# A change to a kernel

A Trainium2 kernel in Tile. Each change is traced through the code before it is run; then its result is given, and at the end why.

## The inputs

From the reference program:

~~~python
kernel_name = 'mk_seq_preln_d1_jaxref_r8_1b1e2f'
_drawn_inputs = setup_inputs
def setup_inputs(seed: int=0):
    np.random.seed(seed)
    _w = jnp.asarray
    def _L0_attn_setup():
        import jax, jax.numpy as jnp
        import numpy as np
        B, T, D = (2, 256, 128)
        H = 16
        HD = D // H
        key = jax.random.key(seed)
        ks = jax.random.split(key, 6)
        s = D ** (-0.5)
        x = jax.random.normal(ks[0], (B, T, D), dtype=jnp.float32)
        Wq = jax.random.normal(ks[1], (D, D), dtype=jnp.float32) * s
        Wk = jax.random.normal(ks[2], (D, D), dtype=jnp.float32) * s
        Wv = jax.random.normal(ks[3], (D, D), dtype=jnp.float32) * s
        Wo = jax.random.normal(ks[4], (D, D), dtype=jnp.float32) * s
        bo = jnp.zeros((D,), dtype=jnp.float32)
        return {'x': x, 'Wq': Wq, 'Wk': Wk, 'Wv': Wv, 'Wo': Wo, 'bo': bo}
    _L0_attn_in = _L0_attn_setup()
    def _L0_ffn_setup():
        import jax, jax.numpy as jnp
        import numpy as np
        TEMPERATURE = 1.0
        TOPK = 2
        key = jax.random.key(seed)
        ks = jax.random.split(key, 6)
        S, B, H, F, E = (256, 4, 128, 512, 8)
        x = jax.random.normal(ks[0], (S, B, H), dtype=jnp.float32)
        gate_w = jax.random.normal(ks[1], (E, H), dtype=jnp.float32) * (1.0 / np.sqrt(H))
        w1 = jax.random.normal(ks[2], (E, H, F), dtype=jnp.float32) * (1.0 / np.sqrt(H))
        b1 = jnp.zeros((E, F), dtype=jnp.float32)
        w2 = jax.random.normal(ks[3], (E, F, H), dtype=jnp.float32) * (1.0 / np.sqrt(F))
        b2 = jnp.zeros((E, H), dtype=jnp.float32)
        return {'x': x, 'gate_w': gate_w, 'w1': w1, 'b1': b1, 'w2': w2, 'b2': b2}
    _L0_ffn_in = _L0_ffn_setup()
    _d = {'L0_attn_x': _L0_attn_in['x'], 'L0_attn_Wq': _L0_attn_in['Wq'], 'L0_attn_Wk': _L0_attn_in['Wk'], 'L0_attn_Wv': _L0_attn_in['Wv'], 'L0_attn_Wo': _L0_attn_in['Wo'], 'L0_attn_bo': _L0_attn_in['bo'], 'L0_ffn_gate_w': _L0_ffn_in['gate_w'], 'L0_ffn_w1': _L0_ffn_in['w1'], 'L0_ffn_b1': _L0_ffn_in['b1'], 'L0_ffn_w2': _L0_ffn_in['w2'], 'L0_ffn_b2': _L0_ffn_in['b2']}
    _x0 = _d['L0_attn_x']
    _d['L0_attn_x'] = jax.random.normal(jax.random.fold_in(jax.random.key(seed), 1), (8, 512, 128), dtype=_x0.dtype)
    del _x0
    return _d
def setup_inputs(seed=0):
    import zlib
    import numpy as np
    out = dict(_drawn_inputs(seed))
    spreads = {'L0_attn_bo': (0.0, 0.1), 'L0_ffn_b1': (0.0, 0.274), 'L0_ffn_b2': (0.0, 0.1)}
    factors = {}
    for name, (base, spread) in spreads.items():
        noise = np.random.default_rng([zlib.crc32(name.encode()), seed]).standard_normal(out[name].shape)
        drawn = base * np.exp(spread * noise) if base else spread * noise
        out[name] = jnp.asarray(drawn.astype(out[name].dtype))
    for name, factor in factors.items():
        out[name] = (out[name] * factor).astype(out[name].dtype)
    return out
~~~

## The kernel

This version passes the check below.

~~~python
from contextlib import ExitStack
import concourse.bass as bass
import concourse.tile as tile
from concourse import mybir
from concourse.bass import ts
from concourse.masks import make_identity, make_causal_mask
from concourse._compat import with_exitstack
F32 = mybir.dt.float32
F32R = mybir.dt.float32r
I32 = mybir.dt.int32
BF16 = mybir.dt.bfloat16
AF = mybir.ActivationFunctionType
ALU = mybir.AluOpType
AX = mybir.AxisListType
PSUM = bass.MemoryType.PSUM
DRAM = bass.MemoryType.DRAM
P = 128
EPS = 1e-5
NEG = -1e30
HIGH = -4096
@with_exitstack
def preln_attn_moe(ctx: ExitStack, tc: tile.TileContext, x, wq, wk, wv, wo, bo,
                   gate_w, w1, b1, w2, b2, out):
    nc = tc.nc
    B, T, D = x.shape
    E, _, F = w1.shape
    H, HD = 16, 8
    NT = T // P
    G, HG = 4, 4
    NP = H // 2
    FC = F // P
    SCALE = HD ** -0.5
    KS, KT = 62, 64
    LEAD = 0.65
    S_UNITS = (((3, 0),), ((0, 0), (2, P)), ((1, 0),))
    T_UNITS = (((0, 0),), ((1, 0), (3, 3 * P)), ((2, 0),))
    GROUPS = ((0, 1, 2, 3), (4, 5, 6), (7,))
    def tiles_of(n):
        return (2 * n * T + E * (P - 1)) // P
    MAXT = max(tiles_of(len(g)) for g in GROUPS)
    WB1, WB2 = 2 * F, 2 * F + FC
    WROW = WB2 + D
    const = ctx.enter_context(tc.tile_pool(name="const", bufs=1))
    work = ctx.enter_context(tc.tile_pool(name="work", bufs=2))
    small = ctx.enter_context(tc.tile_pool(name="small", bufs=2))
    dram = ctx.enter_context(tc.tile_pool(name="dram", bufs=2, space=DRAM))
    slots = ctx.enter_context(tc.tile_pool(name="slots", bufs=1, space=DRAM))
    ps_sc = ctx.enter_context(tc.tile_pool(name="ps_sc", bufs=2, space=PSUM))
    ps_mm = ctx.enter_context(tc.tile_pool(name="ps_mm", bufs=2, space=PSUM))
    ps_o = ctx.enter_context(tc.tile_pool(name="ps_o", bufs=1, space=PSUM))
    ps_y = ctx.enter_context(tc.tile_pool(name="ps_y", bufs=1, space=PSUM))
    def load_x(b):
        t = work.tile([P, NT, D], F32, tag="x", name=f"x_{b}", bufs=3)
        nc.sync.dma_start(out=t, in_=x[b].rearrange("(c p) d -> p c d", p=P))
        return t
    xt = {0: load_x(0)}
    def load_w(w, name):
        t = const.tile([P, D], F32, tag=name, name=name)
        nc.sync.dma_start(out=t, in_=w)
        return t
    wq_sb, wk_sb = load_w(wq, "wq_sb"), load_w(wk, "wk_sb")
    wv_sb, wo_sb = load_w(wv, "wv_sb"), load_w(wo, "wo_sb")
    bo_sb = const.tile([P, D], F32, tag="bo", name="bo_sb")
    nc.sync.dma_start(out=bo_sb, in_=bo.partition_broadcast(P))
    ident = const.tile([P, P], F32, tag="ident", name="ident")
    make_identity(nc, ident)
    ident_bf = const.tile([P, P], BF16, tag="identbf", name="ident_bf")
    nc.vector.tensor_copy(ident_bf, ident)
    mask = const.tile([P, P], F32, tag="mask", name="mask")
    make_causal_mask(nc, mask, mask_val=NEG)
    mask_bf = const.tile([P, 2, P], BF16, tag="maskbf", name="mask_bf")
    for k in range(2):
        nc.vector.tensor_copy(mask_bf[:, k, :], mask)
    mhalf = const.tile([P, NT], F32, tag="mhalf", name="mhalf")
    nc.gpsimd.memset(mhalf, -0.5)
    ones = const.tile([P, 32], F32, tag="ones", name="ones")
    nc.vector.memset(ones, 1.0)
    rev = const.tile([P, NT, E], F32, tag="rev", name="rev")
    q2_buf, k2_buf, va_buf = [], [], []
    def packed_buffers(k):
        q2 = const.tile([P, NP, T], F32R, tag=f"q2{k}", name=f"q2{k}")
        k2 = const.tile([P, NP, T], F32R, tag=f"k2{k}", name=f"k2{k}")
        nc.vector.memset(q2.bitcast(F32), 0.0)
        nc.gpsimd.memset(k2.bitcast(F32), 0.0)
        for u in range(2):
            nc.scalar.dma_start(
                out=k2[64 * u + KS : 64 * u + KT].bitcast(F32).rearrange(
                    "p n t -> p (n t)"
                ).rearrange("p (a r) -> p a r", r=32),
                in_=ones[0:2].unsqueeze(1).to_broadcast([2, NP * T // 32, 32]),
            )
        q2_buf.append(q2)
        k2_buf.append(k2)
        va = const.tile([P, NT, H, 32], F32, tag=f"va{k}", name=f"va{k}")
        nc.gpsimd.memset(va, 0.0)
        nc.gpsimd.memset(va[:, :, :, HD : HD + 1], 1.0)
        va_buf.append(va)
    packed_buffers(0)
    def mm_tile(name):
        return ps_mm.tile([P, T], F32, tag="mm", name=name)
    lower_bf = const.tile([P, P], BF16, tag="lowerbf", name="lower_bf")
    ones_bf = const.tile([P, P], BF16, tag="onesbf", name="ones_bf")
    number = const.tile([1, MAXT, E], F32, tag="number", name="number")
    zero = const.tile([P, D], F32, tag="zero", name="zero")
    gwT = const.tile([P, E], F32, tag="gwT", name="gwT")
    b1T = const.tile([P, E, FC], F32, tag="b1T", name="b1T")
    wrows = slots.tile([E, P, WROW], F32, tag="wrows", name="wrows")
    xs, ys = [], []
    for k, g in enumerate(GROUPS):
        n = tiles_of(len(g))
        xs.append(slots.tile([n * P, D], F32, tag=f"xs{k}", name=f"xs{k}"))
        ys.append(slots.tile([n * P, D], F32, tag=f"ys{k}", name=f"ys{k}"))
    def setup():
        yield -0.62
        packed_buffers(1)
        yield -0.5
        nc.gpsimd.memset(lower_bf, 1.0)
        nc.gpsimd.affine_select(
            out=lower_bf, in_=lower_bf, pattern=[[1, P]], compare_op=ALU.is_gt,
            fill=0.0, base=0, channel_multiplier=-1,
        )
        nc.gpsimd.memset(ones_bf, 1.0)
        nc.gpsimd.iota(
            number, pattern=[[1, MAXT], [0, E]], base=0, channel_multiplier=0,
            allow_small_or_imprecise_dtypes=True,
        )
        nc.gpsimd.memset(zero, 0.0)
        for e in range(E):
            nc.gpsimd.memset(rev[:, :, e : e + 1], float(E - e))
        gw_raw = const.tile([E, D], F32, tag="gwraw", name="gw_raw")
        nc.sync.dma_start(out=gw_raw, in_=gate_w)
        b1_raw = const.tile([E * FC, P], F32, tag="b1raw", name="b1_raw")
        nc.sync.dma_start(out=b1_raw, in_=b1.rearrange("e (c f) -> (e c) f", f=P))
        yield 0.4
        for dst, src, n in ((gwT, gw_raw, E), (b1T, b1_raw, E * FC)):
            pt = mm_tile(f"setup_{dst.name}")
            nc.tensor.transpose(pt[:, :n], src, ident[:n, :n])
            nc.vector.tensor_copy(
                dst if n == E else dst.rearrange("p e c -> p (e c)"), pt[:, :n]
            )
        yield 0.5
        nc.sync.dma_start(
            out=wrows[:, :, WB1:WB2].rearrange("e p c -> p e c"), in_=b1T
        )
        nc.sync.dma_start(
            out=wrows[:, :, WB2:].rearrange("e p h -> p e h"),
            in_=b2.partition_broadcast(P),
        )
        for e in range(E):
            yield 0.6 + 0.3 * e
            nc.sync.dma_start(out=wrows[e, :, 0:F], in_=w1[e])
            nc.sync.dma_start(
                out=wrows[e, :, F : 2 * F].rearrange("p (c h) -> p c h", c=FC),
                in_=w2[e].rearrange("(c p) h -> p c h", p=P),
            )
        for k in range(len(GROUPS)):
            yield 3.1 + 0.3 * k
            nc.sync.dma_start(
                out=xs[k].rearrange("(c p) d -> p c d", p=P),
                in_=zero.unsqueeze(1).to_broadcast([P, xs[k].shape[0] // P, D]),
            )
    def layernorm_T(src, name, t):
        stats = small.tile([P, NT, 6], F32, tag="stats", name=f"stats_{name}")
        mv = small.tile([P, NT, 2], F32, tag="mv", name=f"mv_{name}")
        for c in range(NT):
            nc.vector.bn_stats(stats[:, c, :], src[:, c, :])
            nc.vector.bn_aggr(mv[:, c, :], stats[:, c, :])
        rstd = small.tile([P, NT], F32, tag="rstd", name=f"rstd_{name}")
        ve = small.tile([P, NT], F32, tag="ve", name=f"ve_{name}")
        nc.vector.tensor_scalar(ve, mv[:, :, 1], EPS, None, ALU.add)
        nc.gpsimd.tensor_tensor(rstd, ve, mhalf, ALU.pow)
        yield t[0]
        xn = work.tile(
            [P, NT, D], F32, tag=f"xn{name[0]}", name=f"xn_{name}",
            bufs=1 if name[0] == "a" else 5,
        )
        for c in range(NT):
            nc.vector.tensor_scalar(
                xn[:, c, :], src[:, c, :], mv[:, c, 0:1], rstd[:, c : c + 1],
                ALU.subtract, ALU.mult,
            )
        yield t[1]
        pt = mm_tile(f"xnTp_{name}")
        for c in range(NT):
            nc.tensor.transpose(pt[:, ts(c, P)], xn[:, c, :], ident)
        xnT = work.tile([P, T], F32, tag=f"xnT{name[0]}", name=f"xnT_{name}", bufs=1)
        nc.scalar.copy(xnT, pt)
        return xn, xnT
    packed, shifted, attended, added = set(), set(), set(), set()
    def project():
        for b in range(B):
            yield b - 1.8
            if b > 0:
                xt[b] = load_x(b)
            yield b - 1.30
            _, xnT = yield from layernorm_T(xt[b], f"a{b}", (b - 1.27, b - 1.23))
            yield b - 1.20
            half = work.tile([P, 4, T], F32, tag="half", name=f"half_{b}", bufs=1)
            halves = dram.tile([4, P, T], F32, tag="halves", name=f"halves_{b}")
            for s, w in enumerate((wq_sb, wk_sb)):
                pq = mm_tile(f"pq_{b}_{s}")
                nc.tensor.matmul(pq, lhsT=w, rhs=xnT, start=True, stop=True)
                hi, lo = half[:, 2 * s, :], half[:, 2 * s + 1, :]
                nc.vector.tensor_scalar(
                    hi.bitcast(I32), pq.bitcast(I32), HIGH, None, ALU.bitwise_and
                )
                nc.vector.tensor_tensor(lo, pq, hi, ALU.subtract)
                yield b - 1.16 + 0.06 * s
                nc.sync.dma_start(
                    out=halves[2 * s : 2 * s + 2].rearrange("s p t -> p s t"),
                    in_=half[:, 2 * s : 2 * s + 2, :],
                )
            nc.gpsimd.tensor_tensor(
                xt[b], xt[b], bo_sb.unsqueeze(1).to_broadcast([P, NT, D]), ALU.add
            )
            assert b < 2 or (b - 2, G - 1, 2) in shifted
            yield b - 0.99
            assert b < 2 or (b - 2, G - 1) in attended
            for s, (dst, order) in enumerate(
                ((q2_buf[b % 2], (0, 0, 1, 1)), (k2_buf[b % 2], (0, 1, 0, 1)))
            ):
                for c, l in enumerate(order):
                    nc.sync.dma_start(
                        out=dst[c::8].bitcast(F32),
                        in_=halves[2 * s + l].rearrange("(n r) t -> r n t", n=NP),
                    )
            packed.add(b)
            yield b - 0.85
            assert b < 2 or b - 2 in added
            pv = mm_tile(f"pv_{b}")
            for c in range(NT):
                nc.tensor.matmul(
                    pv[:, ts(c, P)], lhsT=xnT[:, ts(c, P)], rhs=wv_sb, start=True,
                    stop=True,
                )
            nc.scalar.copy(
                va_buf[b % 2].rearrange("p c h r -> p (c h) r")[:, :, 0:HD],
                pv.rearrange("p (n d) -> p n d", d=HD),
            )
    def shifts():
        late = []
        def transposed(b, g, nh):
            pt = mm_tile(f"nmTp_{b}_{g}")
            nc.tensor.transpose(
                pt[:32, :P], nh.rearrange("p u n t l -> p (u n t l)"), ident
            )
            nmT = small.tile([32, P], F32, tag="nmT", name=f"nmT_{b}_{g}")
            nc.scalar.copy(nmT, pt[:32, :P])
            late.append(lambda: rows(b, g, nmT))
        def rows(b, g, nmT):
            for u in range(2):
                for l in range(2):
                    r = 64 * u + KS + l
                    nc.sync.dma_start(
                        out=q2_buf[b % 2][r : r + 1, 2 * g : 2 * g + 2].bitcast(F32),
                        in_=nmT[16 * u + l : 16 * u + 16 : 2],
                    )
            shifted.add((b, g, 2))
        for b in range(B):
            for g in range(G):
                t0 = b - LEAD + g / G
                yield t0
                assert b in packed
                q2, k2 = q2_buf[b % 2], k2_buf[b % 2]
                nm = small.tile([P, 2, 2, NT], F32, tag="nm", name=f"nm_{b}_{g}")
                for pr in range(2):
                    n = 2 * g + pr
                    for i, unit in enumerate(S_UNITS):
                        yield t0 + (3 * pr + i) / 24
                        ps = ps_sc.tile([P, 2, T], F32, tag="sc", name=f"s_{b}_{n}_{i}")
                        for u in range(2):
                            r = slice(64 * u, 64 * u + KS)
                            for t, at in unit:
                                W = (t + 1) * P
                                nc.tensor.matmul(
                                    ps[:, u, at : at + W], lhsT=q2[r, n, ts(t, P)],
                                    rhs=k2[r, n, :W], start=(at == 0), stop=False,
                                    skip_group_check=True,
                                )
                        m = len(unit)
                        for u in range(2):
                            if m == 1:
                                t, _ = unit[0]
                                dst = ps[:, u, ts(t, P)]
                            else:
                                dst = ps[:, u, :].rearrange(
                                    "p (a q) -> p a q", q=P
                                )[:, 0:4:3, :]
                            nc.tensor.matmul(
                                dst, lhsT=ident_bf,
                                rhs=mask_bf if m == 2 else mask_bf[:, 0, :],
                                start=False, stop=True, skip_group_check=True,
                            )
                        for t, at in unit:
                            nc.vector.tensor_reduce(
                                nm[:, :, pr, t],
                                ps[:, :, at : at + (t + 1) * P],
                                AX.X, ALU.max, negate=True,
                            )
                        if late:
                            late.pop(0)()
                nh = small.tile([P, 2, 2, NT, 2], F32, tag="nh", name=f"nh_{b}_{g}")
                nc.vector.tensor_scalar(
                    nh[:, :, :, :, 0].bitcast(I32), nm.bitcast(I32), HIGH, None,
                    ALU.bitwise_and,
                )
                nc.vector.tensor_tensor(
                    nh[:, :, :, :, 1], nm, nh[:, :, :, :, 0], ALU.subtract
                )
                late.append(lambda b=b, g=g, nh=nh: transposed(b, g, nh))
        while late:
            late.pop(0)()
            yield B - LEAD + 0.05
    x1, x1d = {}, {}
    def attend():
        products, late, on, po_of = [], [], {}, {}
        def go_on():
            ready = late[:1]
            del late[:1]
            if products:
                products.pop(0)()
            for step in ready:
                step()
        def product(b, g, pts, unit, first, last):
            va = va_buf[b % 2]
            if first:
                po_of[b, g] = ps_o.tile([P, T], F32, tag="po", name=f"po_{b}_{g}")
            po = po_of[b, g]
            for j, at in unit:
                for pr in range(2):
                    for u in range(2):
                        h = 2 * pr + u
                        nc.tensor.matmul(
                            po[32 * h : 32 * h + 32, j * P :],
                            lhsT=va[:, j, HG * g + h, :],
                            rhs=pts[pr][:, u, at : at + T - j * P],
                            start=(first and j == 0), stop=(last and j == 2),
                        )
            if last:
                ob = work.tile([P, T], F32, tag="ob", name=f"ob_{b}_{g}", bufs=1)
                nc.scalar.copy(ob, po)
                late.append(lambda: divide(b, ob, g))
                if g == G - 1:
                    added.add(b)
        def divide(b, ob, g):
            if g == 0:
                on[b] = work.tile([P, NT, D], F32, tag="on", name=f"on_{b}", bufs=1)
            pt = mm_tile(f"oqp_{b}_{g}")
            for t in range(NT):
                nc.tensor.transpose(pt[:, ts(t, P)], ob[:, ts(t, P)], ident)
            oq = pt.rearrange("p (k r) -> p k r", r=32)
            rd = small.tile([P, NT * HG], F32, tag="rd", name=f"rd_{b}_{g}")
            nc.vector.reciprocal(rd, oq[:, :, HD])
            nc.vector.tensor_tensor(
                on[b].rearrange("p t (g h d) -> p t g h d", g=G, h=HG)[:, :, g],
                pt.rearrange("p (t h r) -> p t h r", t=NT, h=HG)[:, :, :, 0:HD],
                rd.rearrange("p (t h) -> p t h", t=NT).unsqueeze(3).to_broadcast(
                    [P, NT, HG, HD]
                ),
                ALU.mult,
            )
            if g == G - 1:
                late.append(lambda: out_T(b))
        def out_T(b):
            pt = mm_tile(f"oTp_{b}")
            for t in range(NT):
                nc.tensor.transpose(pt[:, ts(t, P)], on[b][:, t, :], ident)
            oT = work.tile([P, T], F32, tag="oT", name=f"oT_{b}", bufs=1)
            nc.scalar.copy(oT, pt)
            late.append(lambda: out_project(b, oT))
        def out_project(b, oT):
            pp = mm_tile(f"pp_{b}")
            for t in range(NT):
                nc.tensor.matmul(
                    pp[:, ts(t, P)], lhsT=oT[:, ts(t, P)], rhs=wo_sb, start=True,
                    stop=True,
                )
            x1[b] = work.tile([P, NT, D], F32, tag="x1", name=f"x1_{b}")
            nc.vector.tensor_tensor(
                x1[b], pp.rearrange("p (c d) -> p c d", c=NT), xt[b], ALU.add
            )
        for b in range(B):
            for g in range(G):
                yield b + g / G
                assert (b, g, 2) in shifted
                q2, k2 = q2_buf[b % 2], k2_buf[b % 2]
                for i, unit in enumerate(T_UNITS):
                    pts = []
                    for pr in range(2):
                        yield b + g / G + (2 * i + pr + 0.5) / 24
                        n = 2 * g + pr
                        ps = ps_sc.tile([P, 2, T], F32, tag="sc", name=f"st_{b}_{n}_{i}")
                        for u in range(2):
                            r = slice(64 * u, 64 * u + KT)
                            for j, at in unit:
                                nc.tensor.matmul(
                                    ps[:, u, at : at + T - j * P],
                                    lhsT=k2[r, n, ts(j, P)], rhs=q2[r, n, j * P :],
                                    start=(at == 0), stop=True, skip_group_check=True,
                                )
                        W = sum(T - j * P for j, _ in unit)
                        pt = work.tile(
                            [P, 2, T], F32, tag="pt", name=f"pt_{b}_{n}_{i}", bufs=4
                        )
                        nc.scalar.activation(
                            pt[:, :, :W], ps[:, :, :W], AF.Exp, scale=SCALE
                        )
                        for j, at in unit:
                            d = pt[:, :, at : at + P]
                            nc.gpsimd.affine_select(
                                out=d, in_=d, pattern=[[0, 2], [1, P]],
                                compare_op=ALU.is_ge, fill=0.0, base=0,
                                channel_multiplier=-1,
                            )
                        pts.append(pt)
                        go_on()
                    products.append(lambda b=b, g=g, pts=pts, unit=unit, i=i: product(
                        b, g, pts, unit, i == 0, i == 2))
                attended.add((b, g))
        t = B
        while products or late:
            t += 0.5 / 24
            yield t
            go_on()
    gate = const.tile([P, B, 2, NT], F32, tag="gate", name="gate")
    pick = const.tile([P, B, 2, NT * E], F32, tag="pick", name="pick")
    rank = const.tile([P, B, NT * E], F32, tag="rank", name="rank")
    xn2, carry, slot, owner, scatters = {}, {}, {}, {}, {}
    V = nc.vector
    def route():
        for b in range(B):
            group = next(g for g in GROUPS if b in g)
            now = [b + 1.26]
            def soon():
                now[0] += 0.035
                return now[0]
            yield now[0]
            x1d[b] = dram.tile([P, NT, D], F32, tag="x1d", name=f"x1d_{b}", bufs=B)
            nc.sync.dma_start(out=x1d[b], in_=x1[b])
            xn2[b], x2T = yield from layernorm_T(x1[b], f"f{b}", (soon(), soon()))
            yield soon()
            pl = mm_tile(f"pl_{b}")
            for c in range(NT):
                nc.tensor.matmul(
                    pl[:, c * E : (c + 1) * E], lhsT=x2T[:, ts(c, P)], rhs=gwT,
                    start=True, stop=True,
                )
            def t8(tag, dtype=F32):
                return small.tile([P, NT, E], dtype, tag=tag, name=f"{tag}_{b}", bufs=1)
            def t1(tag):
                return small.tile([P, NT], F32, tag=tag, name=f"{tag}_{b}", bufs=1)
            def wide(a):
                return a.unsqueeze(2).to_broadcast([P, NT, E])
            lg = pl[:, : NT * E].rearrange("p (c e) -> p c e", e=E)
            mx = t1("mx")
            V.tensor_reduce(mx, lg, AX.X, ALU.max)
            ls = t8("ls")
            V.tensor_tensor(ls, lg, wide(mx), ALU.subtract)
            ex = t8("ex")
            nc.scalar.activation(ex, ls, AF.Exp)
            yield soon()
            sm = t1("sm")
            V.tensor_reduce(sm, ex, AX.X, ALU.add)
            rs = t1("rs")
            V.reciprocal(rs, sm)
            pb = t8("pb")
            V.tensor_tensor(pb, ex, wide(rs), ALU.mult)
            left = pb
            for k in range(2):
                m = gate[:, b, k, :]
                V.tensor_reduce(m, left, AX.X, ALU.max)
                eq = t8(f"eq{k}")
                V.tensor_tensor(eq, left, wide(m), ALU.is_equal)
                V.tensor_tensor(eq, eq, rev, ALU.mult)
                km = t1(f"km{k}")
                V.tensor_reduce(km, eq, AX.X, ALU.max)
                f = pick[:, b, k, :].rearrange("p (c e) -> p c e", e=E)
                V.tensor_tensor(f, eq, wide(km), ALU.is_equal)
                if k == 0:
                    left = t8("left")
                    V.scalar_tensor_tensor(left, f, -2.0, pb, ALU.mult, ALU.add)
                yield soon()
            sel = t8("sel", BF16)
            V.tensor_tensor(
                sel.rearrange("p c e -> p (c e)"), pick[:, b, 0, :], pick[:, b, 1, :],
                ALU.add,
            )
            before = small.tile([P, NT + 1, E], BF16, tag="before", name=f"before_{b}")
            if b == group[0]:
                V.memset(before[:, 0, :], 0.0)
            else:
                V.tensor_copy(before[:, 0, :], carry[b - 1])
            for c in range(NT):
                V.tensor_tensor(
                    before[:, c + 1, :], before[:, c, :], sel[:, c, :], ALU.add
                )
            carry[b] = before[:, NT, :]
            yield soon()
            pr = mm_tile(f"pr_{b}")
            nc.tensor.matmul(
                pr[:, : NT * E], lhsT=lower_bf, rhs=sel.rearrange("p c e -> p (c e)"),
                start=True, stop=False,
            )
            nc.tensor.matmul(
                pr[:, : NT * E], lhsT=ones_bf,
                rhs=before[:, 0:NT, :].rearrange("p c e -> p (c e)"), start=False,
                stop=True,
            )
            V.tensor_copy(rank[:, b, :], pr[:, : NT * E])
            if b == group[-1]:
                yield soon()
                yield from dispatch(GROUPS.index(group), soon)
    def dispatch(k, soon):
        group = GROUPS[k]
        b0, n = group[0], len(group)
        nt = tiles_of(n)
        pc = mm_tile(f"pc_{k}")
        nc.tensor.matmul(
            pc[:, :E], lhsT=ones_bf, rhs=carry[group[-1]], start=True, stop=True
        )
        def row(tag, dtype=F32):
            return small.tile([P, E], dtype, tag=tag, name=f"{tag}_{k}", bufs=1)
        up = row("up", I32)
        V.tensor_scalar(up, pc[:, :E], float(P - 1), None, ALU.add)
        V.tensor_scalar(up, up, 7, None, ALU.arith_shift_right)
        tiles = row("tiles")
        V.tensor_copy(tiles, up)
        ends = row("ends")
        V.tensor_tensor_scan(ends, ones[:, :E], tiles, 0.0, ALU.mult, ALU.add)
        first = row("first")
        V.tensor_tensor(first, ends, tiles, ALU.subtract)
        V.tensor_scalar(first, first, float(P), None, ALU.mult)
        at = small.tile([P, n * NT, E], F32, tag="at", name=f"at_{k}", bufs=1)
        V.tensor_tensor(
            at, rank[:, b0 : b0 + n, :].rearrange("p b (c e) -> p (b c) e", e=E),
            first.unsqueeze(1).to_broadcast([P, n * NT, E]), ALU.add,
        )
        slot[k] = small.tile([P, 2, n * NT], I32, tag="slot", name=f"slot_{k}")
        yield soon()
        for j in range(2):
            mine = small.tile(
                [P, n * NT, E], F32, tag="mine", name=f"mine_{k}_{j}", bufs=1
            )
            V.tensor_tensor(
                mine.rearrange("p (b c) e -> p b (c e)", b=n),
                at.rearrange("p (b c) e -> p b (c e)", b=n),
                pick[:, b0 : b0 + n, j, :], ALU.mult,
            )
            place = small.tile(
                [P, n * NT], F32, tag="place", name=f"place_{k}_{j}", bufs=1
            )
            V.tensor_reduce(place, mine, AX.X, ALU.add)
            V.tensor_copy(slot[k][:, j, :], place)
        yield soon()
        past = small.tile([1, nt, E], F32, tag="past", name=f"past_{k}", bufs=1)
        V.tensor_tensor(
            past, ends[0:1].unsqueeze(1).to_broadcast([1, nt, E]), number[:, :nt, :],
            ALU.is_le,
        )
        own = small.tile([1, nt], F32, tag="own", name=f"own_{k}", bufs=1)
        V.tensor_reduce(own, past, AX.X, ALU.add)
        owner[k] = small.tile([1, nt], I32, tag="owner", name=f"owner_{k}")
        V.tensor_scalar(owner[k], own, float(E - 1), None, ALU.min)
        sent = []
        for i in range(n * NT):
            yield now_plus(soon, 0.03 if k < len(GROUPS) - 1 else 0.0)
            for j in range(2):
                ins = nc.gpsimd.indirect_dma_start(
                    out=xs[k],
                    out_offset=bass.IndirectOffsetOnAxis(
                        ap=slot[k][:, j, i : i + 1], axis=0
                    ),
                    in_=xn2[b0 + i // NT][:, i % NT, :], in_offset=None,
                )
                for other in sent:
                    tc.declare_no_dep(
                        ins.ins, other, reason="every token and choice has its own slot"
                    )
                sent.append(ins.ins)
        scatters[k] = sent
    def now_plus(soon, more):
        return soon() + more - 0.035 if more else soon()
    def experts():
        for k, group in enumerate(GROUPS):
            t0, pace = TILES_AT[k]
            yield t0
            yield from expert_tiles(k, group, t0, pace)
    def expert_tiles(k, group, t0, pace):
        nt = tiles_of(len(group))
        wt, yo = {}, {}
        def fetch(i):
            if i < nt:
                e = nc.sync.value_load(owner[k][0:1, i : i + 1], min_val=0, max_val=E - 1)
                wt[i] = work.tile([P, WROW], F32, tag="wt", name=f"wt_{k}_{i}", bufs=4)
                nc.sync.dma_start(
                    out=wt[i],
                    in_=wrows[bass.ds(e, 1)].rearrange("o p w -> p (o w)"),
                )
        def rows(q):
            return slice(4 * q * P, min(4 * q + 4, nt) * P)
        def second(i, hT):
            q, a = divmod(i, 4)
            if a == 0:
                yo[q] = work.tile([P, 4, D], F32, tag="yo", name=f"yo_{k}_{q}")
            py = ps_y.tile([P, D], F32, tag="py", name=f"py_{k}_{i}")
            for c in range(FC):
                nc.tensor.matmul(
                    py, lhsT=hT[:, c, :], rhs=wt[i][:, F + c * D : F + (c + 1) * D],
                    start=(c == 0), stop=(c == FC - 1),
                )
            nc.vector.tensor_tensor(yo[q][:, a, :], py, wt[i][:, WB2:], ALU.add)
        def store(i):
            q, a = divmod(i, 4)
            if a == 3 or i == nt - 1:
                nc.sync.dma_start(
                    out=ys[k][rows(q)].rearrange("(a p) h -> p a h", p=P),
                    in_=yo[q][:, : a + 1, :],
                )
        def gather(q):
            m = min(4, nt - 4 * q)
            xg = work.tile([P, 4, D], F32, tag="xg", name=f"xg_{k}_{q}")
            ins = nc.sync.dma_start(
                out=xg[:, :m, :], in_=xs[k][rows(q)].rearrange("(a p) d -> p a d", p=P)
            )
            for other in scatters[k]:
                tc.add_manual_dep(
                    ins.ins, other.name,
                    mybir.DependencyInfo(
                        mybir.DependencyClass.Sync, mybir.DependencyReason.DATA
                    ),
                    reason="rows of any scatter may stand here",
                )
            return xg
        def transposed(q, xg):
            m = min(4, nt - 4 * q)
            pt = mm_tile(f"xgTp_{k}_{q}")
            for j in range(m):
                nc.tensor.transpose(pt[:, ts(j, P)], xg[:, j, :], ident)
            t = work.tile([P, T], F32, tag="xgT", name=f"xgT_{k}_{q}")
            nc.scalar.copy(t[:, : m * P], pt[:, : m * P])
            return t
        for i in range(3):
            fetch(i)
        xg = gather(0)
        yield t0 + 0.1
        nxt = transposed(0, xg)
        late = None
        for i in range(nt):
            q, a = divmod(i, 4)
            if a == 0:
                xgT = nxt
                if 4 * q + 4 < nt:
                    xg = gather(q + 1)
            t = t0 + 0.1 + pace * (i + 1)
            yield t
            ph = mm_tile(f"ph_{k}_{i}")
            for c in range(FC):
                nc.tensor.matmul(
                    ph[:, ts(c, P)], lhsT=wt[i][:, ts(c, P)], rhs=xgT[:, ts(a, P)],
                    start=True, stop=True,
                )
            hT = work.tile([P, FC, P], F32, tag="hT", name=f"hT_{k}_{i}")
            for c in range(FC):
                bias = wt[i][:, WB1 + c : WB1 + c + 1]
                if c < 2:
                    nc.scalar.activation(hT[:, c, :], ph[:, ts(c, P)], AF.Relu, bias=bias)
                else:
                    nc.vector.tensor_scalar(
                        hT[:, c, :], ph[:, ts(c, P)], bias, 0.0, ALU.add, ALU.max
                    )
            yield t + 0.4 * pace
            if i > 0:
                second(*late)
            late = (i, hT)
            yield t + 0.7 * pace
            if i > 0:
                store(i - 1)
            fetch(i + 3)
            if a == 2 and 4 * q + 4 < nt:
                nxt = transposed(q + 1, xg)
        t += pace
        yield t
        second(*late)
        yield t + 0.2 * pace
        store(nt - 1)
        for s, b in enumerate(group):
            ot = work.tile([P, NT, D], F32, tag="ot", name=f"ot_{b}")
            nc.sync.dma_start(out=ot, in_=x1d[b])
            for c in range(NT):
                for j in range(2):
                    y = work.tile([P, D], F32, tag="y", name=f"y_{b}_{c}_{j}", bufs=4)
                    nc.gpsimd.indirect_dma_start(
                        out=y, out_offset=None, in_=ys[k],
                        in_offset=bass.IndirectOffsetOnAxis(
                            ap=slot[k][:, j, s * NT + c : s * NT + c + 1], axis=0
                        ),
                    )
                    V.scalar_tensor_tensor(
                        ot[:, c, :], y, gate[:, b, j, c : c + 1], ot[:, c, :],
                        ALU.mult, ALU.add,
                    )
                t += 0.03
                yield t
            nc.sync.dma_start(out=out[b].rearrange("(c p) d -> p c d", p=P), in_=ot)
    TILES_AT = ((5.2, 0.085), (8.45, 0.05), (10.2, 0.05))
    lanes = []
    for gen in (setup(), project(), shifts(), attend(), route(), experts()):
        lanes.append([next(gen), len(lanes), gen])
    while lanes:
        lane = min(lanes)
        try:
            lane[0] = max(lane[0], next(lane[2]))
        except StopIteration:
            lanes.remove(lane)
_INS = ['L0_attn_x', 'L0_attn_Wq', 'L0_attn_Wk', 'L0_attn_Wv', 'L0_attn_Wo', 'L0_attn_bo',
        'L0_ffn_gate_w', 'L0_ffn_w1', 'L0_ffn_b1', 'L0_ffn_w2', 'L0_ffn_b2']
_OUTS = [((8, 512, 128), 'float32')]
def kernel(**inputs):
    import numpy as _np
    import concourse.bacc as _bacc
    import concourse.tile as _tile
    from concourse import mybir as _mybir
    from concourse.bass_utils import run_bass_kernel_spmd as _run
    nc = _bacc.Bacc("TRN2", target_bir_lowering=False, num_devices=1)
    arrays, args = {}, []
    for name in _INS:
        a = _np.ascontiguousarray(inputs[name])
        arrays[f"in_{name}_dram"] = a
        args.append(nc.dram_tensor(f"in_{name}_dram", a.shape, _mybir.dt.from_np(a.dtype), kind="ExternalInput").ap())
    for i, (shape, dtype) in enumerate(_OUTS):
        dt = _mybir.dt.from_np(_np.dtype(dtype))
        args.append(nc.dram_tensor(f"out_{i}_dram", shape, dt, kind="ExternalOutput").ap())
    with _tile.TileContext(nc) as tc:
        preln_attn_moe(tc, *args)
    r = _run(nc, [arrays], core_ids=[0])
    return r.results[0]["out_0_dram"]
~~~

## The check

Each version is built for the chip and then run in the instruction-level simulator with its race detector on. The run must end, and the outputs must be finite and agree with the reference within bounds. A version can fail by a data race, a semaphore race, a deadlock, NaN or inf, wrong values, a read of memory that it has not written, or a refusal by the build. The simulator fills memory that was never written with NaN and refuses most reads of bytes that still belong to an earlier tile. Tile gives a tile its slot at its first write; tiles of one tag take their slots in the order in which the code first writes them, while other ready work may be reordered; a deadlock over slots is found when the kernel is built.

## Change 1, to the kernel above

~~~diff
--- before.py
+++ after.py
@@ -706,12 +706,13 @@
     lanes = []
     for gen in (setup(), project(), shifts(), attend(), route(), experts()):
         lanes.append([next(gen), len(lanes), gen])
-    while lanes:
-        lane = min(lanes)
-        try:
-            lane[0] = max(lane[0], next(lane[2]))
-        except StopIteration:
-            lanes.remove(lane)
+    with tc.manual_schedule():
+        while lanes:
+            lane = min(lanes)
+            try:
+                lane[0] = max(lane[0], next(lane[2]))
+            except StopIteration:
+                lanes.remove(lane)
 _INS = ['L0_attn_x', 'L0_attn_Wq', 'L0_attn_Wk', 'L0_attn_Wv', 'L0_attn_Wo', 'L0_attn_bo',
         'L0_ffn_gate_w', 'L0_ffn_w1', 'L0_ffn_b1', 'L0_ffn_w2', 'L0_ffn_b2']
 _OUTS = [((8, 512, 128), 'float32')]
~~~

### Trace

1. The diff has one hunk. The `while lanes:` loop is indented under `with tc.manual_schedule():`; its body is unchanged. No shape, index, pool, tag or `bufs` value is altered. Everything the six generators emit after their first `yield` is now traced inside the block. What runs before the first yields (`load_x(0)`, the weight loads, the masks, `packed_buffers(0)`) stays outside.

2. The definition of `tc.manual_schedule` is not printed, and the Trainium skill does not say what it does. The trace order is the same as before, because `min(lanes)` and the yields are untouched, so every `assert` (`packed`, `shifted`, `attended`, `added`) meets the same sets. What the printed lines can show is whether this trace order is runnable when each engine keeps it. The test for each tag: is the last reader of the tile `bufs` places earlier traced before the first write of the new tile? If so, every wait points backwards in the trace and no cycle forms.

3. Tag `x`, `bufs=3`. `load_x(b)` is traced at b−1.8. `x_{b-3}` is last read in `out_project(b-3)`. For batch c, the last `product` of g=3 is appended after the `go_on` at c+0.75+5.5/24. Each `go_on` takes `ready = late[:1]` before running the product. So c+1+0.5/24 runs the product, +1.5/24 `divide`, +2.5/24 `out_T`, +3.5/24 `out_project`, which is c+1.146. With c=b−3 that is b−1.854, ahead of b−1.8. For b=3: read at 1.146, write at 1.2. For b=7: 5.146, then 5.2. The margin is 0.054 and the order is backwards-pointing.

4. Tag `mm`, two slots, shared by five lanes. Does any `mm` tile stay live over a yield while two others are written? `xnTp` is copied by `nc.scalar.copy(xnT, pt)` before the next yield. `pq` is read for `hi` and `lo` before `yield b - 1.16 + 0.06 * s`. `pl` is read by `mx` and `ls` before `yield soon()`. `pc` is read by `up` at once. `ph` feeds the four `hT` writes before `yield t + 0.4 * pace`. `pv`, `pr`, `nmTp`, `oqp`, `oTp`, `pp`, `xgTp` and the setup tiles are consumed in the step that writes them. Each reader precedes the next `mm` write.

5. Tags `sc`, `pt`, `po`, `ob`, `on`. An `sc` tile is read by `tensor_reduce` or the `Exp` activation within its own step. `pt` has `bufs=4`: unit i writes two tiles, and `product(i)` runs in the `go_on` after the first tile of unit i+1. Live at that point are 3 tiles; the first tile of unit i+2 takes the slot of a unit-i tile already read. `po` (`bufs=1`) is copied to `ob` at the end of the last product, before the next group's first product. `ob` is read by `divide` one `go_on` later. `on_b` is read by `out_T` at b+1.104, and `on_{b+1}` is first written at b+1.25+1.5/24. No slot is asked for early.

6. Single-slot tags in `project`. `xna` is read by its transposes in the same step. `xnTa_b` is written at b−1.23; `xnTa_{b-1}` was last read by `pv` at b−1.85. `half_{b-1}` was read by DMAs at b−2.16 and b−2.10. `halves` is read at b−0.99. In `shifts`, `nh` is read one unit later and `nmT` one unit after that, both with two slots, so the queue `late` empties long before reuse.

7. Tag `x1`, two slots: `x1_b` is written at b+1.146, and `x1_{b-2}` was last read by the `xn` step of `route` near b−0.67. Route can run behind its nominal clock only through `lane[0] = max(...)`, checked next.

8. Tag `xnf`, `bufs=5`, read by the scatters of `dispatch`. Route for b=3 starts at 4.26. The `soon()` calls give 4.295, 4.33, 4.365, 4.40, 4.435, 4.47, 4.505, then 4.54 before `dispatch`, then 4.575 and 4.61. `now_plus` advances `now` by 0.035 and yields the new `now` − 0.005. Sixteen trips end at 4.61+0.56−0.005 = 5.165. `scatters[0]` is set then, before `TILES_AT` 5.2. `xn_f4` takes the fifth slot at 5.33. `xn_f5` at 6.33 reuses the slot of `xn_f0`, scattered by 4.745. `xn_f7` at 8.33 reuses `xn_f2`. Group 1 scatters end at 7.61+0.42−0.005 = 8.025; group 2 at 8.61+0.14 = 8.75. The route lane never overruns b+1.26, which settles step 7.

9. Tag `before`, two slots: `before_b` reads `carry[b-1]` in the other slot and replaces `before_{b-2}`, whose last reader is route b−1 or its dispatch, traced earlier.

10. Tags `slot` and `owner`, two slots each. `tiles_of` gives (4096+1016)//128 = 39, (3072+1016)//128 = 31, (1024+1016)//128 = 15. Group 0: last tile at 5.3+0.085·39 = 8.615, `second` at 8.70, then sixteen combine steps to 8.70+0.48 = 9.18. Those steps read `slot[0]` in `indirect_dma_start`. `slot[1]` is written at 7.575 into the second slot. `slot[2]` is first written after the yield at 8.575, by `V.tensor_copy(slot[k][:, j, :], place)`, and needs the slot of `slot[0]`. Is `slot[0]` released by then? Its readers at 8.717 to 9.18 are traced later. This wait points forwards.

11. Does the forward wait close a cycle? The copy into `slot[2]` sits on VectorE at 8.575. The Trainium skill, page "PSUM — Partial Sum Buffer", states that the ScalarE, VectorE and GpSimdE queues are strict FIFO. The release of `slot[0]` needs all 32 gathers from `ys[0]`. Those need `store(nt - 1)`, which needs `nc.vector.tensor_tensor(yo[q][:, a, :], py, ...)` for tile 38 at 8.70, a VectorE instruction behind the copy. The `hT` chunks c=2,3 of tile 38 at 8.615 are behind it too. A second loop runs through GpSimd: the group 2 scatters at 8.645 to 8.75 read `slot[2]` and mostly stand ahead of the gathers, and tag `y` (`bufs=4`) is freed only by later `V.scalar_tensor_tensor` steps. In trace order, the copy waits for the slot, and the slot waits for work queued after the copy. With ready work free to be reordered, the later VectorE work can pass the copy; with trace order held it cannot.

12. `owner[2]` is written at 8.61. The last read of `owner[0]` is `fetch(38)`, at i=35: t = 5.3+0.085·36 = 8.36, plus 0.0595, so 8.42. That precedes 8.61, and the slot is free.

13. Remaining expert tags. `wt` has four slots: `fetch(i + 3)` replaces `wt[i-1]`, read by `second` earlier in the same trip. `xg`, `xgT`, `yo`, `hT` and `ot` alternate over two slots with readers traced first. `x1d` has `bufs=B`. The one-slot dispatch tiles are read inside their own dispatch.

14. Weighing. Data dependences and values are unchanged, so wrong values or NaN have no source in the printed lines. One tag, `slot`, has three tiles over two slots, with the third written on VectorE at 8.575 while the release of the first depends on VectorE work at 8.615 to 9.18. If the block holds the trace order, that cycle is present on every schedule and is expected to be reported as a deadlock over slots at build time. A pass remains possible only if the copy can still be deferred. The forecast is a deadlock.

Verdict before the run: it deadlocks (chance of passing: 14 in 100).

### Result

The version deadlocked.

~~~text
DeadlockException: Deadlock detected!
Tile slot_2_6646 (needed by I-6658, InstTensorCopy from kernel.py::553) is waiting for a slot of tag 'slot' of pool 'small' (bufs=2); all of that tag's slots are held by slot_0_3246, slot_1_5973.
Tile py_0_38_6698 (needed by I-6699, InstMatmult from kernel.py::607) is waiting for a slot of tag 'py' of pool 'ps_y' (bufs=1); all of that tag's slots are held by py_0_37_6686.
If the tiles on a line above must be live at the same time, raise bufs= for their tag or give some of them another tag.
  line 734, in kernel: with _tile.TileContext(nc) as tc:
~~~

## Trying a fix

Steps 10 and 11 found it: slot_2_6646, needed by the TensorCopy I-6658, waits for slot_0_3246 or slot_1_5973. The py_0_38_6698 line is its consequence: py_0_37_6686 is released by a VectorE add traced behind the copy. A third slot removes the forward wait.

~~~diff
--- before.py
+++ after.py
@@ -536,5 +536,5 @@
             first.unsqueeze(1).to_broadcast([P, n * NT, E]), ALU.add,
         )
-        slot[k] = small.tile([P, 2, n * NT], I32, tag="slot", name=f"slot_{k}")
+        slot[k] = small.tile([P, 2, n * NT], I32, tag="slot", name=f"slot_{k}", bufs=3)
         yield soon()
         for j in range(2):
~~~

With `bufs=3` each of the three groups owns a `slot` tile, so the copy waits for no gather and `py` is freed in order. The largest tile takes 2·16·4 = 128 bytes per partition, so the added space is small. `owner` still has two slots, but `fetch(38)` at 8.42 precedes the write of `owner[2]` after 8.61. The remaining risk is a space total not printed or another wait hidden by this deadlock; neither is apparent. Chance of passing: 88 in 100.

The patched version passed the check.

The run confirms that a third `slot` slot removes the deadlock, that no hidden second fault follows, and that the space suffices; the patched version was not run on a chip. The patch cures the fault for the check: the copy waits for no gather, with no order added and the change kept whole. It gives up one more slot in `small`. Tracing the group 2 copy after the group 0 gathers would be another place, which was not run.

## Why change 1 failed

The rule comes from the check and the message: a tile gets its slot at its first write and waits while earlier tiles hold all `bufs` slots of its tag. A wait on a release that depends on work traced later on the same engine cannot end in trace order. Before the change, ready VectorE work could be reordered past the waiting copy; the result indicates that `tc.manual_schedule()`, which is not printed, holds trace order.

On a chip. The build stops while the instructions are being ordered, so no program exists and nothing reaches a chip.

The trace in hindsight. Steps 10 and 11 decided it. Step 4 says `mm` is "shared by five lanes"; all six call `mm_tile`. Step 6 has `xna` read by its transposes in the same step; `yield t[1]` stands between, so it is written at b−1.27 and read at b−1.23, still before the next write. Step 8 puts the `xnf` writes at 5.33, 6.33 and 8.33; they follow `yield t[0]`, so they fall at 5.295, 6.295 and 8.295, and the read of `x1_{b-2}` that step 7 puts near b−0.67 falls at b−0.705, which changes no order. Step 9 holds only inside a group: `before_0`, `before_4` and `before_7` start with `V.memset` and read no `carry`, and `before_3` is last read by the dispatch of its own group, traced earlier still. Steps 10 and 14 end the readers at "9.18"; the last gathers are traced at 8.70+15·0.03 = 9.15. Steps 2 and 14 rested on the unprinted `tc.manual_schedule`; the message settles that the copy is not passed. Steps 5 and 7 give b+1.104 for `out_T` and b+1.146 for `x1_b`; for b=7 the closing loop of `attend` steps by 0.5/24, so these fall at 8.0625 and 8.083, which changes no order. No step checked tag `py`, which the message also names. The GpSimd loop of step 11 starts at the same wait, is not named in the message, and is absent from the patched version, where `slot[k]` never waits.

To carry over. When a change pins the schedule to trace order, check for each tag that the last reader of the tile `bufs` places earlier is traced before the new tile's first write. Where it is not, check whether that reader depends on the write, by data or by the order of any engine's queue.
